# Flamingo kernel: rescheduling head products, layer-norm pieces and the attention-to-FFN hand-over across all engines

A Trainium2 kernel in raw Bass, reviewed for correctness before it was run.

## The reference

~~~python
import numpy as np
import jax
import jax.numpy as jnp
def _softmax(x, axis=-1):
    return jax.nn.softmax(x, axis=axis)
def _gelu(x):
    return jax.nn.gelu(x, approximate=True)
def _silu(x):
    return jax.nn.silu(x)
def _sigmoid(x):
    return jax.nn.sigmoid(x)
def _layernorm(x, axis=-1, eps=1e-05):
    m = jnp.mean(x, axis=axis, keepdims=True)
    v = jnp.var(x, axis=axis, keepdims=True)
    return (x - m) / jnp.sqrt(v + eps)
def _scatter_add(tgt, idx, src, axis=0):
    return tgt.at[idx].add(src)
def _segment_sum(src, seg, n):
    return jax.ops.segment_sum(src, seg, n)
kernel_name = 'mk_flamingo_gated_d2_seqx_r8_5139f5'
def setup_inputs(seed: int=0):
    np.random.seed(seed)
    _w = jnp.asarray
    def _rec_inputs():
        import jax
        import jax.numpy as jnp
        _rk = jax.random.key(seed)
        x = 7.22e-05 + 1 * jax.random.normal(jax.random.fold_in(_rk, 1), (4, 256, 256), jnp.float32)
        _lenS = 256 - jax.random.randint(jax.random.fold_in(_rk, 7), (4,), 0, max(1, 256 // 4) + 1, jnp.int32)
        _lenS2 = 256 - jax.random.randint(jax.random.fold_in(_rk, 8), (4,), 0, max(1, 256 // 4) + 1, jnp.int32)
        _ctx_1024P = jax.random.normal(jax.random.fold_in(_rk, 11), (4, 16, 128), jnp.float32)
        _ctx_1024c = jax.random.dirichlet(jax.random.fold_in(_rk, 511), 0.3 * jnp.ones((16,), jnp.float32), (4, 256))
        _ctx_1024t = jnp.einsum('bsk,bkd->bsd', _ctx_1024c, _ctx_1024P)
        _ctx_1024t = _ctx_1024t * jax.lax.rsqrt(jnp.mean(jnp.square(_ctx_1024t)) + 1e-12) * 0.953939
        ctx_1024 = 2.81802e-05 + 1.00001 * (_ctx_1024t + 0.3 * jax.random.normal(jax.random.fold_in(_rk, 611), (4, 256, 128), jnp.float32))
        _g = jax.random.normal(jax.random.fold_in(_rk, 9001), (2, 2), jnp.float32)
        _g = jnp.sign(_g) * jnp.maximum(jnp.abs(_g), 1.0) + (_g == 0) * 1.0
        g_xattn = _g[0]
        g_ffn = _g[1]
        return (x, ctx_1024, g_xattn, g_ffn)
    x, ctx_1024, g_xattn, g_ffn = _rec_inputs()
    def _L0_xattn_setup():
        import jax, jax.numpy as jnp
        import numpy as np
        key = jax.random.key(seed)
        ks = jax.random.split(key, 6)
        B, L, N, C, D = (8, 64, 256, 128, 128)
        return {'teacher_logits': jax.random.normal(ks[0], (B, L, N), dtype=jnp.float32), 'teacher_features': jax.random.normal(ks[1], (B, N, C), dtype=jnp.float32), 'Wq': jax.random.normal(ks[2], (D, C), dtype=jnp.float32) * (1.0 / np.sqrt(C)), 'bq': jnp.zeros((D,), dtype=jnp.float32), 'Wk': jax.random.normal(ks[3], (D, C), dtype=jnp.float32) * (1.0 / np.sqrt(C)), 'bk': jnp.zeros((D,), dtype=jnp.float32)}
    _L0_xattn_all = _L0_xattn_setup()
    _L0_xattn_in = {k: v for k, v in _L0_xattn_all.items() if k in ('Wq', 'bq', 'Wk', 'bk')}
    del _L0_xattn_all
    def _L0_ffn_setup():
        import jax, jax.numpy as jnp
        import numpy as np
        NUM_EXPERTS = 32
        TOP_K = 8
        THRESHOLD = 0.8
        HIDDEN = 256
        INTER = 96
        key = jax.random.key(seed)
        k1, k2, k3, k4 = jax.random.split(key, 4)
        hidden_states = jax.random.normal(k1, (2, 128, HIDDEN), jnp.float32)
        gate_weight = jax.random.normal(k2, (NUM_EXPERTS, HIDDEN), jnp.float32) * 0.02
        gate_up_proj = jax.random.normal(k3, (NUM_EXPERTS, 2 * INTER, HIDDEN), jnp.float32) * 0.02
        down_proj = jax.random.normal(k4, (NUM_EXPERTS, HIDDEN, INTER), jnp.float32) * 0.02
        return {'hidden_states': hidden_states, 'gate_weight': gate_weight, 'gate_up_proj': gate_up_proj, 'down_proj': down_proj}
    _L0_ffn_all = _L0_ffn_setup()
    _L0_ffn_in = {k: v for k, v in _L0_ffn_all.items() if k in ('gate_weight', 'gate_up_proj', 'down_proj')}
    del _L0_ffn_all
    def _L1_xattn_setup():
        import jax, jax.numpy as jnp
        import numpy as np
        EPS = 1e-05
        def rmsnorm(x, g, eps=EPS):
            var = jnp.mean(jnp.square(x), axis=-1, keepdims=True)
            return x * jax.lax.rsqrt(var + eps) * g
        key = jax.random.key(seed)
        ks = jax.random.split(key, 8)
        B, Sq, Skv = (2, 512, 64)
        dim, cdim, H, D = (256, 128, 16, 128)
        inner = H * D
        s = lambda f: 1.0 / np.sqrt(f)
        return {'hidden_states': jax.random.normal(ks[0], (B, Sq, dim), jnp.float32), 'encoder_hidden_states': jax.random.normal(ks[1], (B, Skv, cdim), jnp.float32), 'Wq': jax.random.normal(ks[2], (dim, inner), jnp.float32) * s(dim), 'Wk': jax.random.normal(ks[3], (cdim, inner), jnp.float32) * s(cdim), 'Wv': jax.random.normal(ks[4], (cdim, inner), jnp.float32) * s(cdim), 'Wo': jax.random.normal(ks[5], (inner, dim), jnp.float32) * s(inner), 'gq': jnp.ones((D,), jnp.float32), 'gk': jnp.ones((D,), jnp.float32)}
    _L1_xattn_all = _L1_xattn_setup()
    _L1_xattn_in = {k: v for k, v in _L1_xattn_all.items() if k in ('Wq', 'Wk', 'Wv', 'Wo', 'gq', 'gk')}
    del _L1_xattn_all
    def _L1_ffn_setup():
        import jax, jax.numpy as jnp
        import numpy as np
        HIDDEN = 256
        INTER = 704
        B, S = (2, 256)
        def _ternary(key, shape):
            return jax.random.randint(key, shape, -1, 2).astype(jnp.float32)
        key = jax.random.key(seed)
        ks = jax.random.split(key, 7)
        x = jax.random.normal(ks[0], (B, S, HIDDEN), dtype=jnp.float32)
        gate_w = _ternary(ks[1], (INTER, HIDDEN))
        up_w = _ternary(ks[2], (INTER, HIDDEN))
        down_w = _ternary(ks[3], (HIDDEN, INTER))
        gate_s = jax.random.uniform(ks[4], (INTER,), minval=0.01, maxval=0.1, dtype=jnp.float32)
        up_s = jax.random.uniform(ks[5], (INTER,), minval=0.01, maxval=0.1, dtype=jnp.float32)
        down_s = jax.random.uniform(ks[6], (HIDDEN,), minval=0.01, maxval=0.1, dtype=jnp.float32)
        return {'x': x, 'gate_w': gate_w, 'up_w': up_w, 'down_w': down_w, 'gate_s': gate_s, 'up_s': up_s, 'down_s': down_s}
    _L1_ffn_all = _L1_ffn_setup()
    _L1_ffn_in = {k: v for k, v in _L1_ffn_all.items() if k in ('gate_w', 'up_w', 'down_w', 'gate_s', 'up_s', 'down_s')}
    del _L1_ffn_all
    return {'x': x, 'ctx_1024': ctx_1024, 'g_xattn': g_xattn, 'g_ffn': g_ffn, 'L0_xattn_Wq': _L0_xattn_in['Wq'], 'L0_xattn_bq': _L0_xattn_in['bq'], 'L0_xattn_Wk': _L0_xattn_in['Wk'], 'L0_xattn_bk': _L0_xattn_in['bk'], 'L0_ffn_gate_weight': _L0_ffn_in['gate_weight'], 'L0_ffn_gate_up_proj': _L0_ffn_in['gate_up_proj'], 'L0_ffn_down_proj': _L0_ffn_in['down_proj'], 'L1_xattn_Wq': _L1_xattn_in['Wq'], 'L1_xattn_Wk': _L1_xattn_in['Wk'], 'L1_xattn_Wv': _L1_xattn_in['Wv'], 'L1_xattn_Wo': _L1_xattn_in['Wo'], 'L1_xattn_gq': _L1_xattn_in['gq'], 'L1_xattn_gk': _L1_xattn_in['gk'], 'L1_ffn_gate_w': _L1_ffn_in['gate_w'], 'L1_ffn_up_w': _L1_ffn_in['up_w'], 'L1_ffn_down_w': _L1_ffn_in['down_w'], 'L1_ffn_gate_s': _L1_ffn_in['gate_s'], 'L1_ffn_up_s': _L1_ffn_in['up_s'], 'L1_ffn_down_s': _L1_ffn_in['down_s']}
def reference(x, ctx_1024, g_xattn, g_ffn, L0_xattn_Wq, L0_xattn_bq, L0_xattn_Wk, L0_xattn_bk, L0_ffn_gate_weight, L0_ffn_gate_up_proj, L0_ffn_down_proj, L1_xattn_Wq, L1_xattn_Wk, L1_xattn_Wv, L1_xattn_Wo, L1_xattn_gq, L1_xattn_gk, L1_ffn_gate_w, L1_ffn_up_w, L1_ffn_down_w, L1_ffn_gate_s, L1_ffn_up_s, L1_ffn_down_s):
    import jax
    import jax.numpy as jnp
    def _L0_xattn_ref(teacher_logits, teacher_features, Wq, bq, Wk, bk):
        import jax, jax.numpy as jnp
        import numpy as np
        query = jnp.einsum('bnc,dc->bnd', teacher_features, Wq) + bq
        key = jnp.einsum('bnc,dc->bnd', teacher_features, Wk) + bk
        energy = jnp.einsum('bnd,bmd->bnm', query, key)
        attention = jax.nn.softmax(energy, axis=-1)
        x_m = jnp.einsum('bln,bmn->blm', teacher_logits, attention)
        return x_m
    def _L0_ffn_ref(hidden_states, gate_weight, gate_up_proj, down_proj):
        import jax, jax.numpy as jnp
        import numpy as np
        NUM_EXPERTS = 32
        TOP_K = 8
        THRESHOLD = 0.8
        HIDDEN = 256
        INTER = 96
        B, S, H = hidden_states.shape
        x = hidden_states.reshape(-1, H)
        logits = x @ gate_weight.T
        probs = jax.nn.softmax(logits.astype(jnp.float32), axis=-1).astype(logits.dtype)
        top_vals, top_idx = jax.lax.top_k(probs, TOP_K)
        renorm = top_vals / jnp.clip(jnp.sum(top_vals, axis=-1, keepdims=True), 1e-12)
        cum = jnp.cumsum(renorm, axis=-1)
        num_keep = jnp.minimum(jnp.sum((cum < THRESHOLD).astype(jnp.int32), axis=-1) + 1, TOP_K)
        active = jnp.arange(TOP_K)[None, :] < num_keep[:, None]
        rw = top_vals * active.astype(top_vals.dtype)
        rw = rw / jnp.clip(jnp.sum(rw, axis=-1, keepdims=True), 1e-12)
        combine = jnp.sum(jax.nn.one_hot(top_idx, NUM_EXPERTS, dtype=rw.dtype) * rw[..., None], axis=1)
        def body(acc, params):
            w_gu, w_d, ce = params
            gu = x @ w_gu.T
            g, u = jnp.split(gu, 2, axis=-1)
            h = jax.nn.silu(g) * u
            return (acc + h @ w_d.T * ce[:, None], None)
        out, _ = jax.lax.scan(body, jnp.zeros_like(x), (gate_up_proj, down_proj, combine.T))
        return out.reshape(B, S, H)
    def _L1_xattn_ref(hidden_states, encoder_hidden_states, Wq, Wk, Wv, Wo, gq, gk):
        import jax, jax.numpy as jnp
        import numpy as np
        EPS = 1e-05
        def rmsnorm(x, g, eps=EPS):
            var = jnp.mean(jnp.square(x), axis=-1, keepdims=True)
            return x * jax.lax.rsqrt(var + eps) * g
        B, Sq, _ = hidden_states.shape
        Skv = encoder_hidden_states.shape[1]
        D = gq.shape[0]
        H = Wq.shape[1] // D
        scale = 1.0 / np.sqrt(D)
        q = (hidden_states @ Wq).reshape(B, Sq, H, D)
        k = (encoder_hidden_states @ Wk).reshape(B, Skv, H, D)
        v = (encoder_hidden_states @ Wv).reshape(B, Skv, H, D)
        q = rmsnorm(q, gq)
        k = rmsnorm(k, gk)
        scores = jnp.einsum('bqhd,bkhd->bhqk', q, k) * scale
        attn = jax.nn.softmax(scores, axis=-1)
        out = jnp.einsum('bhqk,bkhd->bqhd', attn, v)
        out = out.reshape(B, Sq, H * D)
        return out @ Wo
    def _L1_ffn_ref(x, gate_w, up_w, down_w, gate_s, up_s, down_s):
        import jax, jax.numpy as jnp
        import numpy as np
        HIDDEN = 256
        INTER = 704
        B, S = (2, 256)
        def _ternary(key, shape):
            return jax.random.randint(key, shape, -1, 2).astype(jnp.float32)
        b, s, h = x.shape
        xf = x.reshape(b * s, h)
        g = jnp.einsum('th,ih->ti', xf, gate_w) * gate_s
        u = jnp.einsum('th,ih->ti', xf, up_w) * up_s
        hdn = jax.nn.silu(g) * u
        out = jnp.einsum('ti,hi->th', hdn, down_w) * down_s
        return out.reshape(b, s, -1)
    x = x + jnp.tanh(g_xattn[0]) * _L0_xattn_ref(_layernorm(x, axis=-1), ctx_1024, L0_xattn_Wq, L0_xattn_bq, L0_xattn_Wk, L0_xattn_bk)
    x = x + jnp.tanh(g_ffn[0]) * _L0_ffn_ref(_layernorm(x, axis=-1), L0_ffn_gate_weight, L0_ffn_gate_up_proj, L0_ffn_down_proj)
    x = x + jnp.tanh(g_xattn[1]) * _L1_xattn_ref(_layernorm(x, axis=-1), ctx_1024, L1_xattn_Wq, L1_xattn_Wk, L1_xattn_Wv, L1_xattn_Wo, L1_xattn_gq, L1_xattn_gk)
    x = x + jnp.tanh(g_ffn[1]) * _L1_ffn_ref(_layernorm(x, axis=-1), L1_ffn_gate_w, L1_ffn_up_w, L1_ffn_down_w, L1_ffn_gate_s, L1_ffn_up_s, L1_ffn_down_s)
    return x
_drawn_inputs = setup_inputs
def setup_inputs(seed=0):
    import zlib
    import numpy as np
    out = dict(_drawn_inputs(seed))
    spreads = {'g_ffn': (-1.0, 0.6),
     'L0_xattn_bq': (0.0, 0.1),
     'L0_xattn_bk': (0.0, 2.0),
     'L1_xattn_gq': (1.0, 0.6),
     'L1_xattn_gk': (1.0, 0.535)}
    factors = {'L0_ffn_gate_weight': 8.0, 'L0_ffn_gate_up_proj': 8.0, 'L0_ffn_down_proj': 8.0}
    for name, (base, spread) in spreads.items():
        noise = np.random.default_rng([zlib.crc32(name.encode()), seed]).standard_normal(out[name].shape)
        drawn = base * np.exp(spread * noise) if base else spread * noise
        out[name] = jnp.asarray(drawn.astype(out[name].dtype))
    for name, factor in factors.items():
        out[name] = (out[name] * factor).astype(out[name].dtype)
    return out
~~~

## The kernel before

This version passed the check below.

Parts that the change does not touch are left out, as marked.

~~~python
from contextlib import ExitStack
import concourse.bass as bass
from concourse import mybir
P = 128
BATCH, SEQ, DIM, CDIM = 4, 256, 256, 128
TOK = BATCH * SEQ
TILES = TOK // P
HALF = 512
HTILES = HALF // P
KT = DIM // P
OT_ = DIM // P
EXPERTS, TOPK, INTER = 32, 8, 96
THRESHOLD = 0.8
GROUP = 4
GROUPS = EXPERTS // GROUP
PARTS = INTER // 32
MW = 3 * DIM
HEADS, HD = 16, 128
FF = 704
FFT = FF // P
FFR = FF - FFT * P
EPS = 1e-5
# ... lines 23 to 26 left out
ALU = mybir.AluOpType
ACT = mybir.ActivationFunctionType
AX = mybir.AxisListType
BQ, BK, GQ, GK, DS, GS = 0, 1, 2, 3, 4, 6
US = GS + FFT
TAIL = US + FFT
NCOLS = TAIL + 1
# ... lines 34 to 40 left out
def flamingo(nc, x_d, ctxn_d, ctxT_d, w0_d, cols_d, tailg_d, tailu_d, gates_d, gw_d, moe_d,
             wq_d, wk_d, wv_d, wo_d, wff_d, w2t_d, out_d, comb_d):
    ctx = ExitStack()
    with ctx:
        base = (nc.sbuf_base + 31) // 32 * 32
        top = [0]
        def place(name, shape, dt=F32, at=None):
            size = 4 if dt != BF16 else 2
            for s in shape[1:]:
# ... lines 50 to 58 left out
        def sem(name):
            return ctx.enter_context(nc.semaphore(name))
        bank = [ctx.enter_context(nc.psum_tensor(f"bank{i}", [P, 512], F32)) for i in range(8)]
# ... lines 62 to 64 left out
        OT = [place(f"OT{h}", [P, OT_, HALF], at=lnat + h * 4096) for h in range(2)]
# ... lines 66 to 95 left out
        R = top[0]
# ... lines 97 to 99 left out
        A = place("A", [P, TILES, SEQ], at=phat + 16384)
        AT = place("AT", [P, BATCH, 2, SEQ], at=phat + 24576)
# ... lines 102 to 125 left out
        CE = place("CE", [P, GROUPS, TOK], at=phat)
# ... lines 127 to 166 left out
        WFT = 2 * FFT + 1 + FFT
# ... lines 168 to 172 left out
        S = {}
# ... lines 174 to 177 left out
        NIT = GROUPS * PARTS
# ... lines 179 to 213 left out
        def three(mm, out, wh_, wl_, mhi, mlo, start, stop):
            mm(out, wl_, mhi, start=start, stop=False, skip_group_check=True)
            mm(out, wh_, mhi, start=False, stop=False, skip_group_check=True)
            return mm(out, wh_, mlo, start=False, stop=stop, skip_group_check=True)
        def apart(engine, sem_, value):
            engine.wait_ge(sem_, value)
        def tile_cols(i, n=P):
            return slice(i * n, (i + 1) * n)
        LAST = 2 * HEADS - 1
        def all_heads(engine, step):
            for h in range(2):
                for N in ((0, 1), (HEADS, HEADS + 1))[h]:
                    step(N % HEADS, h, N % 2, N)
                with engine.Fori(1, HEADS // 2 - 2) as pair:
                    for par in range(2):
                        step(2 * pair + par, h, par, None)
                for N in range(h * HEADS + HEADS - 4, (h + 1) * HEADS):
                    step(N % HEADS, h, N % 2, N)
        def ahead(n, h, d):
            N = n + h * HEADS + d
            return (N % HEADS, N // HEADS, N) if isinstance(n, int) else (n + d, h, N)
        BACK = {HEADS - 4: (1, 0), HEADS - 3: (1, 1), 2 * HEADS - 4: (2, 0), 2 * HEADS - 3: (2, 1)}
        TURN = {HEADS - 2: (3, 0), HEADS - 1: (3, 1), 2 * HEADS - 2: (4, 0), 2 * HEADS - 1: (4, 1)}
        PIECE = 384
        HPB = (4, 5, 6, 7, 4, 5, 7, 7)
        block = ctx.enter_context(nc.Block())
        @block.sync
        def _(sp):
            sp.dma_start(ctxT[:], ctxT_d).then_inc(ld_ctxT, 16)
            sp.dma_start(w0[:], w0_d).then_inc(ld_ctxT, 16)
            sp.dma_start(cols[:, 0:TAIL], cols_d).then_inc(ld_small, 16)
            sp.dma_start(cols[0:FFR, TAIL:NCOLS], tailg_d).then_inc(ld_small, 16)
            sp.dma_start(cols[FFR:2 * FFR, TAIL:NCOLS], tailu_d).then_inc(ld_small, 16)
            sp.dma_start(gates[:], gates_d.partition_broadcast(P)).then_inc(ld_small, 16)
            for h in range(2):
                c = slice(h * HTILES, (h + 1) * HTILES)
                sp.dma_start(x[:, c, :], x_d.rearrange("(t p) d -> p t d", p=P)[:, c, :]).then_inc(ld_x[h], 16)
                c = tile_cols(h, HEADS * HD // 2)
# ... lines 252 to 254 left out
            def load_expert_tile(m, t, first):
                if not first:
                    apart(sp, ld_x[0], 16)
                    sp.wait_ge(w_lo, (m - 1) * PARTS + t + 1)
# ... lines 259 to 281 left out
            def load_ph(n, N):
                if not (isinstance(N, int) and N == 0):
                    apart(sp, ld_x[0], 16)
                    sp.wait_ge(omm, N)
                for dst, src in ((phhi, PHhi), (phlo, PHlo)):
                    sp.dma_start(f32(dst[:]), f32(src[:].rearrange("p h o -> p (h o)")[:, bass.ts(n, DIM)])).then_inc(ph_ld, 16)
            def head_loads(n, h, par, at):
# ... lines 289 to 291 left out
                if at == 0:
                    sp.wait_ge(p_lo, 4)
                load_ph(n, n + h * HEADS)
                if at == 1:
                    sp.wait_ge(p_lo, 8)
                if h == 0 and at is None:
                    c = bass.ts(n - 2, PIECE)
# ... lines 299 to 312 left out
        def _(pool):
# ... lines 314 to 328 left out
            ch = [1]
            def rstd_of(group):
                k, tt = group
                pool.wait_ge(ln_var, k + 1)
# ... lines 333 to 345 left out
            def key_scale(m, c):
                nc.gpsimd.tensor_tensor(rk[:, bass.ds(m, 1), c * 4:(c + 1) * 4].rearrange("p a b -> p (a b)"),
                                        kss[:, bass.ds(m, 1), c * 4:(c + 1) * 4].rearrange("p a b -> p (a b)"),
                                        mhalf[:, 0:4], ALU.pow).then_inc(rk_ok, 1)
            def key_squares(m, c, first=False):
                if not first:
                    pool.wait_ge(sq_sum, m * 4 + c)
                kv = kraw[:, bass.ds(m, 1), c * 512:(c + 1) * 512].rearrange("p a b -> p (a b)")
                nc.gpsimd.tensor_tensor(ksq[:], kv, kv, ALU.mult).then_inc(sq_ok, 1)
            def moe_pool(m, last=False):
                for t in range(PARTS):
                    it = m * PARTS + t
# ... lines 358 to 380 left out
            def norm_keys(n, H, N):
                nc.gpsimd.tensor_tensor(
                    kn[:], kraw[:, H * HTILES:(H + 1) * HTILES, bass.ts(n, HD)],
                    rk[:, H * HTILES:(H + 1) * HTILES, bass.ds(n, 1)].broadcast_to([P, HTILES, HD]),
                    ALU.mult).then_inc(kn_ok, 1)
            def query_scale(N, par):
                pool.wait_ge(q_ssout, N + 1)
                nc.gpsimd.tensor_tensor(qsc[par][:], qss[:], mhalf[:, 0:HTILES], ALU.pow).then_inc(q_sc, 1)
            def softmax_norm(N, par, b):
                pool.wait_ge(s_rec, 2 * N + b + 1)
                pm = Pm[par][:, b]
                nc.gpsimd.tensor_tensor(pm, pm, prec[par][:, b, :].unsqueeze(2).broadcast_to([P, 2, SEQ]),
                                        ALU.mult).then_inc(s_norm, 1)
            def query_weights_low(N):
                pool.wait_ge(wq_h, N + 1)
                nc.gpsimd.tensor_tensor(wqlo[:].rearrange("p a b -> p (a b)"), wqraw[:],
                                        f32(wqhi[:].rearrange("p a b -> p (a b)")), ALU.subtract).then_inc(wq_s, 1)
            def head_pool(n, h, par, at):
                N = n + h * HEADS
                if at is None or at + 2 <= LAST:
                    pool.wait_ge(kt_tr, N + 2)
                    norm_keys(*ahead(n, h, 2))
                softmax_norm(N, par, 0)
                if at != LAST:
                    query_scale(N + 1, 1 - par)
                softmax_norm(N, par, 1)
                if at is None or at + 2 <= LAST:
                    query_weights_low(N + 2)
                if h == 1 and at is None:
                    pool.wait_ge(ff_hi, n - 1)
                    flat = "p a b -> p (a b)"
                    c = bass.ts(n - 2, PIECE)
                    nc.gpsimd.tensor_tensor(wflo[:].rearrange(flat)[:, c], wff[:].rearrange(flat)[:, c],
                                            f32(wfhi[:].rearrange(flat)[:, c]), ALU.subtract).then_inc(ff_lo, 1)
                if at == 2 * HEADS - 4:
                    pool.wait_ge(ff_hi, 12)
                    nc.gpsimd.tensor_tensor(wflo2[:, 0, :], wff[:, WFT - 1, :], f32(wfhi[:, WFT - 1, :]),
                                            ALU.subtract).then_inc(ff_lo, 1)
                    pool.wait_ge(ff_lo, 11)
                    r = slice(FFR, 2 * FFR)
                    nc.gpsimd.tensor_tensor(wflo2[r, 1, :], wff[r, WFT, :], f32(wfhi[r, WFT, :]),
                                            ALU.subtract).then_inc(ff_lo, 1)
                    pool.wait_ge(ff_lo, 12)
                if at in BACK:
                    k, piece = BACK[at]
                    rstd_of((8 + 2 * k + piece, (k % 2) * HTILES + 2 * piece))
            pool.wait_ge(rk_ok, 4 * TILES)
            norm_keys(0, 0, 0)
            query_weights_low(0)
            query_weights_low(1)
            query_scale(0, 0)
            pool.wait_ge(kt_tr, 1)
            norm_keys(1, 0, 1)
            all_heads(pool, head_pool)
            for i in range(2):
                rstd_of((14 + i, HTILES + 2 * i))
        @block.scalar
        def _(s):
# ... lines 439 to 442 left out
            for h in range(2):
                s.wait_ge(proj, 2 * h + 1)
                act_(q0[:, tile_cols(h, HALF)], bank[h][:], ACT.Identity, bias=cols[:, BQ:BQ + 1]).then_inc(q0_out, 1)
            act_(tg[:], gates[:], ACT.Tanh).then_inc(tgr, 1)
            def key_weights_high(ck):
                s.wait_ge(ld_k[ck // 2], 16)
# ... lines 449 to 492 left out
            def split_high(it, t, m, free):
# ... lines 494 to 496 left out
                act_(whi[t][:], wraw[t][:], ACT.Copy).then_inc(w_hi, 1)
            def moe_act(m, first=False, last=False):
                for t in range(PARTS):
                    it = m * PARTS + t
# ... lines 501 to 505 left out
                    if not (last and t > 0):
                        nx = t + 2
                        split_high(it + 2, nx % PARTS, m + nx // PARTS, not start)
            for t in range(2):
                split_high(t, t, 0, False)
            for h in range(2):
                s.wait_ge(comb_tr, h + 1)
                act_(combT[:, tile_cols(h, HALF)], bank[1 + h][0:EXPERTS, :], ACT.Copy).then_inc(combT_out, 1)
            for h in range(2):
                activate(h, h, False)
            moe_act(0, first=True)
            with s.Fori(1, GROUPS - 1) as m:
                moe_act(m)
            moe_act(GROUPS - 1, last=True)
            def block_end(k, acc, scale):
                act_(OT[k % 2][:, 0, :], bank[acc][:], ACT.Copy, scale=scale).then_inc(ot_a, 1)
            for h in range(2):
                s.wait_ge(down, 2 * NIT - 1 + h)
                block_end(h, h, tg[:, 1:2])
            def head_product_high(j):
                s.wait_ge(pmm, j + 1)
                act_(PHhi[:, 2 * j:2 * j + 2, :].rearrange("p a b -> p (a b)"), bank[HPB[j]][:], ACT.Copy).then_inc(p_hi, 1)
            for j in range(4):
                head_product_high(j)
            act_(ctxhi[:], ctxn[:], ACT.Copy).then_inc(csp, 1)
            xt_high(2, (0, 2), 0)
            def keys_high(N):
                s.wait_ge(kt_tr, N + 1)
                act_(khi[:], bank[3][:], ACT.Copy, scale=gain[:, 0:1]).then_inc(k_hi, 1)
            def query_high(N):
                s.wait_ge(q_mm, N + 1)
                act_(qhi[:], bank[2][:], ACT.Copy).then_inc(q_hi, 1)
                act_(qsq[:], bank[2][:], ACT.Square).then_inc(q_sq, 1)
            def softmax_exp(N, par, b, first):
                s.wait_ge(s_bias, 2 * N + b + 1)
                if not first:
                    s.wait_ge(pt_tr, 2 * N - 3 + b)
                for i in range(2):
                    act_(Pm[par][:, b, i, :], bank[4 + b][:, tile_cols(i, SEQ)], ACT.Exp, bias=nbias[:, b, i:i + 1],
                         scale=qsc[par][:, 2 * b + i:2 * b + i + 1], accum_out=psumr[:, b, i:i + 1]).then_inc(s_exp, 1)
            def probs_high(N, b):
                s.wait_ge(pt_tr, 2 * N + b + 1)
# ... lines 548 to 551 left out
            def head_act(n, h, par, at):
                N = n + h * HEADS
                if at is None or at >= 2:
                    out_high(N - 2)
                if at != LAST:
                    keys_high(N + 1)
                softmax_exp(N, par, 0, at in (0, 1))
                if at in TURN:
                    k, kt = TURN[at]
                    xt_high(k, (2, 2), k % 2, [kt])
                if at == 0:
                    head_product_high(7)
                else:
                    probs_high(N - 1, 0)
                    probs_high(N - 1, 1)
                if at == HEADS + 1:
                    s.wait_ge(omm, HEADS)
                    block_end(2, 0, tg[:, 2:3])
                if at != LAST:
                    query_high(N + 1)
                softmax_exp(N, par, 1, at in (0, 1))
            keys_high(0)
            head_product_high(4)
            head_product_high(5)
            query_high(0)
            head_product_high(6)
            all_heads(s, head_act)
            out_high(LAST - 1)
            for b in range(2):
                probs_high(LAST, b)
            out_high(LAST)
            s.wait_ge(omm, 2 * HEADS)
            block_end(3, 0, tg[:, 2:3])
            def ff_act(H, i):
                k = H * (FFT + 1) + i
                G, U = 4 + 2 * (i % 2), 5 + 2 * (i % 2)
                s.wait_ge(f_g, k + 1)
                if k >= 2:
                    s.wait_ge(f_h, k - 1)
                if i < FFT:
                    act_(act[i % 2][:], bank[G][:], ACT.Silu, scale=cols[:, GS + i:GS + i + 1]).then_inc(f_silu, 1)
                else:
                    act_(act[i % 2][FFR:2 * FFR, :], bank[G][0:FFR, :], ACT.Silu,
                         scale=cols[0:FFR, TAIL:NCOLS]).then_inc(f_silu, 1)
            def ff_high(H, i):
                k = H * (FFT + 1) + i
                s.wait_ge(f_h, k + 1)
                if k >= 2:
                    s.wait_ge(f_down, k - 1)
                r = slice(0, P) if i < FFT else slice(FFR, 2 * FFR)
                act_(hidhi[i % 2][r, :], hid[i % 2][r, :], ACT.Copy).then_inc(f_hi, 1)
            for k in range(2 * (FFT + 1)):
                ff_act(k // (FFT + 1), k % (FFT + 1))
                ff_high(k // (FFT + 1), k % (FFT + 1))
                if k == 3:
                    xt_high(5, (2, 3), 1)
                if k == FFT + 1:
                    s.wait_ge(f_down, FFT + 1)
                    block_end(4, 0, dscale[:, 0:1])
            s.wait_ge(f_down, 2 * (FFT + 1))
            block_end(5, 0, dscale[:, 0:1])
        @block.vector
        def _(v):
            V = nc.vector
            ch = [0]
            def step(ins):
                ins.then_inc(vch, 1)
# ... lines 619 to 622 left out
            def ln_stats(tt):
# ... lines 624 to 629 left out
                settle()
            def ln_apply(k, tt):
                v.wait_ge(ln_rstd, k + 1)
                for t in (tt, tt + 1):
                    V.tensor_scalar(xln[:, t, :], x[:, t, :], mv[:, t, 0:1], rstd[:, t:t + 1],
                                    ALU.subtract, ALU.mult).then_inc(ln_out, 1)
            def xt_low(k, banks, half, kts=range(KT)):
                for kt in kts:
                    v.wait_ge(xt_hi, 2 * k + kt + 1)
                    c = tile_cols(half, HALF)
                    V.tensor_tensor(XTlo[:, kt, c], bank[banks[kt]][:], f32(XThi[:, kt, c]), ALU.subtract).then_inc(xt_lo, 1)
            v.wait_ge(ld_small, 64)
            step(V.scalar_tensor_tensor(out=gain[:], in0=cols[:, GQ:GQ + 1], scalar=float(HD) ** 0.5,
                                        in1=cols[:, GK:GK + 1], op0=ALU.mult, op1=ALU.mult))
            for h in range(2):
                v.wait_ge(proj, 2 * h + 2)
                V.tensor_scalar(k0[:, tile_cols(h, HALF)], bank[2 + h][:], cols[:, BK:BK + 1], None, ALU.add).then_inc(k0_out, 1)
            v.wait_ge(ld_x[0], 16)
            v.wait_ge(ld_x[1], 16)
            ln_stats(0)
            for b in range(BATCH):
                v.wait_ge(energy, b + 1)
                V.tensor_reduce(nmax[:, 2 * b:2 * b + 2], bank[4 + b][:].rearrange("p (i m) -> p i m", i=2), AX.X, ALU.max,
                                negate=True).then_inc(a_max, 1)
                if b:
                    ln_stats(2 * b)
            def normalise(b):
# ... lines 657 to 659 left out
                for i in range(2):
                    tt = 2 * b + i
                    V.tensor_scalar(A[:, tt, :], A[:, tt, :], rsum[:, tt:tt + 1], None, ALU.mult).then_inc(a_norm, 1)
            def add_mix(b):
                v.wait_ge(mix, b + 1)
# ... lines 665 to 759 left out
            def key_sums(m, c):
# ... lines 761 to 763 left out
                V.tensor_scalar(kss[:, bass.ds(m, 1), c * 4:(c + 1) * 4].rearrange("p a b -> p (a b)"), kst[:],
                                HD * EPS, None, ALU.add).then_inc(sq_sum, 1)
            def moe_vec(m, last=False):
                v.wait_ge(ce_ld, 16 * (m + 1))
                for t in range(PARTS):
# ... lines 769 to 778 left out
            moe_vec(GROUPS - 1, last=True)
            def block_end(k, acc, scale):
                V.tensor_scalar(OT[k % 2][:, 1, :], bank[acc][:], scale, None, ALU.mult).then_inc(ot_v, 1)
            def residual(k, i, b):
                tt = (k % 2) * HTILES + 2 * i
# ... lines 784 to 786 left out
                if k < 4:
                    v.wait_ge(x_new, 4 + 2 * k + i + 1)
                    ln_stats(tt)
            def ln_half(k):
                for i in range(2):
                    ln_apply(2 * k + 4 + i, (k % 2) * HTILES + 2 * i)
            for h in range(2):
                v.wait_ge(down, 2 * NIT - 1 + h)
                block_end(h, 2 + h, tg[:, 1:2])
            def head_product_low(j):
                v.wait_ge(p_hi, j + 1)
                ph = PHhi[:, 2 * j:2 * j + 2, :].rearrange("p a b -> p (a b)")
                pl = PHlo[:, 2 * j:2 * j + 2, :].rearrange("p a b -> p (a b)")
                V.tensor_tensor(pl, bank[HPB[j]][:], f32(ph), ALU.subtract).then_inc(p_lo, 1)
            def query_weights_high(N, ld):
                v.wait_ge(wq_ld, ld)
# ... lines 803 to 813 left out
            def query_squares(N):
                v.wait_ge(q_ss, N + 1)
                V.tensor_scalar(qss[:], bank[6][:, 0:HTILES], HD * EPS, None, ALU.add).then_inc(q_ssout, 1)
            def softmax_bias(N, par, b):
                v.wait_ge(s_mm, 2 * N + b + 1)
# ... lines 819 to 824 left out
            def softmax_recip(N, par, b):
                v.wait_ge(s_exp, 4 * N + 2 * b + 2)
                V.reciprocal(prec[par][:, b, :], psumr[:, b, :]).then_inc(s_rec, 1)
            def probs_low(N, b):
                v.wait_ge(pt_hi, 2 * N + b + 1)
                V.tensor_tensor(PTlo[:, b].rearrange("p a b -> p (a b)"), bank[6 + b][:],
                                f32(PThi[:, b].rearrange("p a b -> p (a b)")), ALU.subtract).then_inc(pt_lo, 1)
            def out_low(N):
                v.wait_ge(o_hi, N + 1)
                V.tensor_tensor(olo[:], bank[3][:], f32(ohi[:]), ALU.subtract).then_inc(o_lo, 1)
            flat = "p a b -> p (a b)"
            def head_vec(n, h, par, at):
                N = n + h * HEADS
                if at in (HEADS - 2, LAST - 1):
                    ln_half(TURN[at][0])
                if at is None or at >= 2:
                    out_low(N - 2)
                softmax_bias(N, par, 0)
                softmax_bias(N, par, 1)
                if at != LAST:
                    keys_low(N + 1)
                if at in BACK:
                    residual(*BACK[at], 2)
                if at in TURN:
                    k, kt = TURN[at]
                    xt_low(k, (2, 2), k % 2, [kt])
                if at == 0:
                    head_product_low(7)
                else:
                    probs_low(N - 1, 0)
                    probs_low(N - 1, 1)
                softmax_recip(N, par, 0)
                if at == HEADS + 1:
                    v.wait_ge(omm, HEADS)
                    block_end(2, 1, tg[:, 2:3])
                if at != LAST:
                    query_low(N + 1)
                    query_squares(N + 1)
                if at is None or at + 2 <= LAST:
                    query_weights_high(N + 2, 16 * (N + 3))
                if h == 1 and at is None:
                    v.wait_ge(ld_ff, 16 * 12)
                    c = bass.ts(n - 2, PIECE)
                    V.tensor_copy(wfhi[:].rearrange(flat)[:, c], wff[:].rearrange(flat)[:, c]).then_inc(ff_hi, 1)
                if at == 2 * HEADS - 4:
                    V.tensor_copy(wfhi[:, WFT - 1, :], wff[:, WFT - 1, :]).then_inc(ff_hi, 1)
                    V.tensor_copy(wfhi[FFR:2 * FFR, WFT, :], wff[FFR:2 * FFR, WFT, :]).then_inc(ff_hi, 1)
                softmax_recip(N, par, 1)
            query_weights_high(0, 16)
            residual(0, 0, 0)
            residual(0, 1, 2)
            head_product_low(0)
            ln_half(2)
            for j in range(1, 4):
                head_product_low(j)
            xt_low(2, (0, 2), 0)
            keys_low(0)
            head_product_low(4)
            head_product_low(5)
            query_low(0)
            query_weights_high(1, 32)
            head_product_low(6)
            query_squares(0)
            all_heads(v, head_vec)
            out_low(LAST - 1)
            for b in range(2):
                probs_low(LAST, b)
            out_low(LAST)
            v.wait_ge(omm, 2 * HEADS)
            block_end(3, 1, tg[:, 2:3])
            def ff_vec(H, i):
                k = H * (FFT + 1) + i
                G, U = 4 + 2 * (i % 2), 5 + 2 * (i % 2)
                if i < FFT:
                    v.wait_ge(f_u, H * FFT + i + 1)
                v.wait_ge(f_silu, k + 1)
                if k >= 2:
                    v.wait_ge(f_hi, k - 1)
                if i < FFT:
                    V.scalar_tensor_tensor(out=hid[i % 2][:], in0=bank[U][:], scalar=cols[:, US + i:US + i + 1],
                                           in1=act[i % 2][:], op0=ALU.mult, op1=ALU.mult).then_inc(f_h, 1)
                else:
                    r = slice(FFR, 2 * FFR)
                    V.scalar_tensor_tensor(out=hid[i % 2][r, :], in0=bank[G][r, :], scalar=cols[r, TAIL:NCOLS],
                                           in1=act[i % 2][r, :], op0=ALU.mult, op1=ALU.mult).then_inc(f_h, 1)
                v.wait_ge(f_hi, k + 1)
                r = slice(0, P) if i < FFT else slice(FFR, 2 * FFR)
                V.tensor_tensor(hidlo[i % 2][r, :], hid[i % 2][r, :], f32(hidhi[i % 2][r, :]), ALU.subtract).then_inc(f_lo, 1)
            for k in range(2 * (FFT + 1)):
                ff_vec(k // (FFT + 1), k % (FFT + 1))
                if k == 0:
                    residual(3, 0, 2)
                    residual(3, 1, 3)
                if k == 1:
                    ln_half(5)
                if k == 3:
                    xt_low(5, (2, 3), 1)
                if k == FFT + 1:
                    v.wait_ge(f_down, FFT + 1)
                    block_end(4, 1, dscale[:, 1:2])
                if k == FFT + 3:
                    residual(4, 0, 2)
                    residual(4, 1, 3)
            v.wait_ge(f_down, 2 * (FFT + 1))
            block_end(5, 1, dscale[:, 1:2])
            residual(5, 0, 4)
            residual(5, 1, 5)
        @block.tensor
        def _(pe):
            mm, tr = nc.tensor.matmul, nc.tensor.transpose
            pe.wait_ge(ld_ctxT, 32)
            for j in (0, 2, 1, 3):
                mm(bank[j][:], w0[:, tile_cols(j // 2)], ctxT[:, tile_cols(j % 2, HALF)],
                   start=True, stop=True).then_inc(proj, 1)
            for b in range(BATCH):
                pe.wait_ge(q0_out, b // 2 + 1)
# ... lines 941 to 945 left out
            def key_tiles(ck, tts, first):
                for tt in tts:
# ... lines 948 to 950 left out
                    three(mm, bank[first + tt % 4][:], ctxThi[:, c], ctxTlo[:, c], wkhi[:, bass.ts(ck, 512)],
                          wklo[:, bass.ts(ck, 512)], True, True).then_inc(kmm, 1)
            pe.wait_ge(csp_p, 2)
            key_tiles(0, range(TILES), 0)
# ... lines 955 to 993 left out
            for tt in range(TILES):
                pe.wait_ge(xt_lo, 2 if tt < HTILES else 4)
                for kt in range(KT):
                    ins = three(mm, bank[0][:, tile_cols(tt, EXPERTS)], XThi[:, kt, tile_cols(tt)], XTlo[:, kt, tile_cols(tt)],
# ... lines 998 to 1030 left out
            for j in range(4):
                mm(bank[j][:], zeros[:, 0:P], zeros[:], start=True, stop=False, skip_group_check=True)
            def moe_pe(m, last=False):
                for t in range(PARTS):
                    it = m * PARTS + t
# ... lines 1036 to 1040 left out
            with pe.Fori(0, GROUPS - 1) as m:
                moe_pe(m)
            moe_pe(GROUPS - 1, last=True)
            def block_back(k, i, b):
                pe.wait_ge(ot_a, k + 1)
                pe.wait_ge(ot_v, k + 1)
                for j in range(2):
                    for o in range(OT_):
                        ins = tr(bank[b][:, j * DIM + o * P:j * DIM + (o + 1) * P],
                                 OT[k % 2][:, o, tile_cols(2 * i + j)], ident[:])
                ins.then_inc(ot_tr, 1)
            def head_product(j):
                for i in range(2):
                    ins = mm(bank[HPB[j]][:, tile_cols(i, DIM)], wv[:, 2 * j + i, :], wo[:, 2 * j + i, :],
                             start=True, stop=True)
                ins.then_inc(pmm, 1)
            block_back(0, 0, 0)
            block_back(0, 1, 2)
            pe.wait_ge(ld_v, 32)
            pe.wait_ge(weighted, 2 * NIT)
            for j in range(4):
                head_product(j)
            pe.wait_ge(x_new, 6)
            xt_transpose(2, (0, 2), 0)
            def keys_T(N):
                pe.wait_ge(kn_ok, N + 1)
                for i in range(HTILES):
                    ins = tr(bank[3][:, tile_cols(i)], kn[:, i, :], ident[:])
                ins.then_inc(kt_tr, 1)
            def queries(N, H):
                pe.wait_ge(wq_s, N + 1)
                c = tile_cols(H, HALF)
                for kt in range(KT):
# ... lines 1074 to 1076 left out
            def query_squares(N):
                pe.wait_ge(q_sq, N + 1)
                for i in range(HTILES):
                    ins = mm(bank[6][:, i:i + 1], qsq[:, tile_cols(i)], ones[:], start=True, stop=True)
                ins.then_inc(q_ss, 1)
            def scores(N):
                pe.wait_ge(k_lo, N + 1)
                pe.wait_ge(q_lo, N + 1)
                for b in range(2):
                    if not (isinstance(N, int) and N == 0):
                        pe.wait_ge(s_exp, 4 * N - 2 + 2 * b)
                    kc = tile_cols(b, SEQ)
                    for i in range(2):
# ... lines 1090 to 1093 left out
            def at_last(N):
                return isinstance(N, int) and N == LAST
            def probs_T(N, par):
                for b in range(2):
                    pe.wait_ge(s_norm, 2 * N + b + 1)
# ... lines 1099 to 1105 left out
                    ins.then_inc(pt_tr, 1)
            def weighted_context(N, H):
                pe.wait_ge(k_lo, 2 * HEADS if isinstance(N, int) and N + 2 > LAST else N + 3)
                for b in range(2):
                    pe.wait_ge(pt_lo, 2 * N + b + 1)
# ... lines 1111 to 1114 left out
                ins.then_inc(av, 1)
            def head_output(N, last):
                pe.wait_ge(o_lo, N + 1)
                pe.wait_ge(ph_ld, 32 * (N + 1))
                for o in range(OT_):
                    ins = three(mm, bank[o][:], phhi[:, tile_cols(o)], phlo[:, tile_cols(o)], ohi[:], olo[:], False, last)
                ins.then_inc(omm, 1)
            def open_output():
                for o in range(OT_):
                    mm(bank[o][:], zeros[:, 0:P], zeros[:], start=True, stop=False, skip_group_check=True)
            def head_pe(n, h, par, at):
                N = n + h * HEADS
                scores(N)
                if at != LAST:
                    if at not in (0, 1):
                        pe.wait_ge(o_lo, N - 1)
                    keys_T(N + 1)
                if at not in (0, 1):
                    head_output(N - 2, at == HEADS + 1)
                if at in BACK:
                    block_back(*BACK[at], 2)
                if at in TURN:
                    k, kt = TURN[at]
                    xt_transpose(k, (2, 2), k % 2, [kt])
                if at == 0:
                    head_product(7)
                else:
                    probs_T(N - 1, 1 - par)
                if at in BACK:
                    k, piece = BACK[at]
                    pe.wait_ge(x_new, 4 + 2 * k + piece + 1)
                if at in TURN:
                    k, kt = TURN[at]
                    pe.wait_ge(xt_lo, 2 * k + kt + 1)
                if at != LAST:
                    queries(N + 1, ahead(n, h, 1)[1])
                if at != 0:
                    weighted_context(N - 1, ahead(n, h, -1)[1])
                if at != LAST:
                    query_squares(N + 1)
                if at == HEADS + 1:
                    pe.wait_ge(ot_a, 3)
                    pe.wait_ge(ot_v, 3)
                    open_output()
            pe.wait_ge(ot_a, 2)
            pe.wait_ge(ot_v, 2)
            keys_T(0)
            for j in (4, 5):
                pe.wait_ge(p_lo, j - 3)
                head_product(j)
            pe.wait_ge(xt_lo, 6)
            queries(0, 0)
            open_output()
            pe.wait_ge(p_lo, 4)
            head_product(6)
            query_squares(0)
            pe.wait_ge(csp, 2)
            pe.wait_ge(p_lo, 7)
            all_heads(pe, head_pe)
            head_output(LAST - 1, False)
            probs_T(LAST, 1)
            weighted_context(LAST, 1)
            head_output(LAST, True)
            def ff_gate_up(H, i):
                k = H * (FFT + 1) + i
                G, U = 4 + 2 * (i % 2), 5 + 2 * (i % 2)
                if k >= 2:
                    pe.wait_ge(f_h, k - 1)
                c = tile_cols(H, HALF)
                for j in range(2 if i < FFT else 1):
                    for kt in range(KT):
                        ins = three(mm, bank[(G, U)[j]][:], wfhi[:, 2 * i + j, tile_cols(kt)], wflo[:, 2 * i + j, tile_cols(kt)],
                                    XThi[:, kt, c], XTlo[:, kt, c], kt == 0, kt == KT - 1)
                    ins.then_inc((f_g, f_u)[j], 1)
            def ff_down(H, i):
                k = H * (FFT + 1) + i
                pe.wait_ge(f_lo, k + 1)
                r = slice(0, P) if i < FFT else slice(FFR, 2 * FFR)
                t = 2 * FFT + 1 + i
                for o in range(OT_):
                    low = wflo[:, t, tile_cols(o)] if i < FFT - 1 else wflo2[r, i - FFT + 1, tile_cols(o)]
                    ins = three(mm, bank[o][:], wfhi[r, t, tile_cols(o)], low,
                                hidhi[i % 2][r, :], hidlo[i % 2][r, :], i == 0, i == FFT)
                ins.then_inc(f_down, 1)
            pe.wait_ge(ff_lo, 12)
            ff_gate_up(0, 0)
            ff_gate_up(0, 1)
            pe.wait_ge(xt_lo, 10)
            block_back(3, 0, 2)
            block_back(3, 1, 3)
            for k in range(2 * (FFT + 1)):
                if k == FFT + 1:
                    pe.wait_ge(ot_a, 5)
                    pe.wait_ge(ot_v, 5)
                ff_down(k // (FFT + 1), k % (FFT + 1))
                if k + 2 < 2 * (FFT + 1):
                    if k + 2 == FFT + 1:
                        pe.wait_ge(xt_lo, 12)
                    ff_gate_up((k + 2) // (FFT + 1), (k + 2) % (FFT + 1))
                if k == 2:
# ... lines 1215 to 1221 left out
def kernel(**inputs):
# ... lines 1223 to 1226 left out
    T = np.ascontiguousarray
# ... lines 1228 to 1262 left out
    args = [nc.dram_tensor(k, v.shape, F32, kind="ExternalInput").ap() for k, v in arrays.items()]
    args.append(nc.dram_tensor("result", (TOK, DIM), F32, kind="ExternalOutput").ap())
    args.append(nc.dram_tensor("combine", (EXPERTS, TOK), F32, kind="Internal").ap())
# ... lines 1266 to 1269 left out
~~~

## The change

The change aims to shorten stalls at the seams of the second cross-attention. Head products 0 to 5 get six separate PSUM banks so that they can be issued back to back. The layer norm of each half is applied in two pieces, each one head after its residual, with `rstd_of` moved earlier on the pool engine. At the end, the first FFN gate/up products are interleaved with the last head's work, and the evacuation of block 3 moves behind the first FFN step.

~~~diff
--- before.py
+++ after.py
@@ -234,9 +234,9 @@
             return (N % HEADS, N // HEADS, N) if isinstance(n, int) else (n + d, h, N)
         BACK = {HEADS - 4: (1, 0), HEADS - 3: (1, 1), 2 * HEADS - 4: (2, 0), 2 * HEADS - 3: (2, 1)}
         TURN = {HEADS - 2: (3, 0), HEADS - 1: (3, 1), 2 * HEADS - 2: (4, 0), 2 * HEADS - 1: (4, 1)}
         PIECE = 384
-        HPB = (4, 5, 6, 7, 4, 5, 7, 7)
+        HPB = (3, 4, 5, 6, 7, 1, 7, 7)
         block = ctx.enter_context(nc.Block())
         @block.sync
         def _(sp):
             sp.dma_start(ctxT[:], ctxT_d).then_inc(ld_ctxT, 16)
@@ -400,8 +400,11 @@
                 if at is None or at + 2 <= LAST:
                     pool.wait_ge(kt_tr, N + 2)
                     norm_keys(*ahead(n, h, 2))
                 softmax_norm(N, par, 0)
+                if at in BACK:
+                    k, piece = BACK[at]
+                    rstd_of((8 + 2 * k + piece, (k % 2) * HTILES + 2 * piece))
                 if at != LAST:
                     query_scale(N + 1, 1 - par)
                 softmax_norm(N, par, 1)
                 if at is None or at + 2 <= LAST:
@@ -420,11 +423,8 @@
                     r = slice(FFR, 2 * FFR)
                     nc.gpsimd.tensor_tensor(wflo2[r, 1, :], wff[r, WFT, :], f32(wfhi[r, WFT, :]),
                                             ALU.subtract).then_inc(ff_lo, 1)
                     pool.wait_ge(ff_lo, 12)
-                if at in BACK:
-                    k, piece = BACK[at]
-                    rstd_of((8 + 2 * k + piece, (k % 2) * HTILES + 2 * piece))
             pool.wait_ge(rk_ok, 4 * TILES)
             norm_keys(0, 0, 0)
             query_weights_low(0)
             query_weights_low(1)
@@ -524,9 +524,9 @@
                 block_end(h, h, tg[:, 1:2])
             def head_product_high(j):
                 s.wait_ge(pmm, j + 1)
                 act_(PHhi[:, 2 * j:2 * j + 2, :].rearrange("p a b -> p (a b)"), bank[HPB[j]][:], ACT.Copy).then_inc(p_hi, 1)
-            for j in range(4):
+            for j in range(6):
                 head_product_high(j)
             act_(ctxhi[:], ctxn[:], ACT.Copy).then_inc(csp, 1)
             xt_high(2, (0, 2), 0)
             def keys_high(N):
@@ -570,19 +570,15 @@
                 if at != LAST:
                     query_high(N + 1)
                 softmax_exp(N, par, 1, at in (0, 1))
             keys_high(0)
-            head_product_high(4)
-            head_product_high(5)
             query_high(0)
             head_product_high(6)
             all_heads(s, head_act)
             out_high(LAST - 1)
             for b in range(2):
                 probs_high(LAST, b)
             out_high(LAST)
-            s.wait_ge(omm, 2 * HEADS)
-            block_end(3, 0, tg[:, 2:3])
             def ff_act(H, i):
                 k = H * (FFT + 1) + i
                 G, U = 4 + 2 * (i % 2), 5 + 2 * (i % 2)
                 s.wait_ge(f_g, k + 1)
@@ -602,8 +598,11 @@
                 act_(hidhi[i % 2][r, :], hid[i % 2][r, :], ACT.Copy).then_inc(f_hi, 1)
             for k in range(2 * (FFT + 1)):
                 ff_act(k // (FFT + 1), k % (FFT + 1))
                 ff_high(k // (FFT + 1), k % (FFT + 1))
+                if k == 0:
+                    s.wait_ge(omm, 2 * HEADS)
+                    block_end(3, 0, tg[:, 2:3])
                 if k == 3:
                     xt_high(5, (2, 3), 1)
                 if k == FFT + 1:
                     s.wait_ge(f_down, FFT + 1)
@@ -834,14 +833,15 @@
                 V.tensor_tensor(olo[:], bank[3][:], f32(ohi[:]), ALU.subtract).then_inc(o_lo, 1)
             flat = "p a b -> p (a b)"
             def head_vec(n, h, par, at):
                 N = n + h * HEADS
-                if at in (HEADS - 2, LAST - 1):
-                    ln_half(TURN[at][0])
                 if at is None or at >= 2:
                     out_low(N - 2)
                 softmax_bias(N, par, 0)
                 softmax_bias(N, par, 1)
+                if at is not None and at - 1 in BACK:
+                    k, piece = BACK[at - 1]
+                    ln_apply(8 + 2 * k + piece, (k % 2) * HTILES + 2 * piece)
                 if at != LAST:
                     keys_low(N + 1)
                 if at in BACK:
                     residual(*BACK[at], 2)
@@ -874,11 +874,12 @@
             residual(0, 0, 0)
             residual(0, 1, 2)
             head_product_low(0)
             ln_half(2)
-            for j in range(1, 4):
+            for j in range(1, 3):
                 head_product_low(j)
             xt_low(2, (0, 2), 0)
+            head_product_low(3)
             keys_low(0)
             head_product_low(4)
             head_product_low(5)
             query_low(0)
@@ -889,10 +890,8 @@
             out_low(LAST - 1)
             for b in range(2):
                 probs_low(LAST, b)
             out_low(LAST)
-            v.wait_ge(omm, 2 * HEADS)
-            block_end(3, 1, tg[:, 2:3])
             def ff_vec(H, i):
                 k = H * (FFT + 1) + i
                 G, U = 4 + 2 * (i % 2), 5 + 2 * (i % 2)
                 if i < FFT:
@@ -912,8 +911,10 @@
                 V.tensor_tensor(hidlo[i % 2][r, :], hid[i % 2][r, :], f32(hidhi[i % 2][r, :]), ALU.subtract).then_inc(f_lo, 1)
             for k in range(2 * (FFT + 1)):
                 ff_vec(k // (FFT + 1), k % (FFT + 1))
                 if k == 0:
+                    v.wait_ge(omm, 2 * HEADS)
+                    block_end(3, 1, tg[:, 2:3])
                     residual(3, 0, 2)
                     residual(3, 1, 3)
                 if k == 1:
                     ln_half(5)
@@ -1057,9 +1058,11 @@
             block_back(0, 0, 0)
             block_back(0, 1, 2)
             pe.wait_ge(ld_v, 32)
             pe.wait_ge(weighted, 2 * NIT)
-            for j in range(4):
+            pe.wait_ge(ot_a, 2)
+            pe.wait_ge(ot_v, 2)
+            for j in range(6):
                 head_product(j)
             pe.wait_ge(x_new, 6)
             xt_transpose(2, (0, 2), 0)
             def keys_T(N):
@@ -1136,15 +1139,16 @@
                 if at in TURN:
                     k, kt = TURN[at]
                     xt_transpose(k, (2, 2), k % 2, [kt])
                 if at == 0:
+                    pe.wait_ge(p_lo, 7)
                     head_product(7)
                 else:
                     probs_T(N - 1, 1 - par)
                 if at in BACK:
                     k, piece = BACK[at]
                     pe.wait_ge(x_new, 4 + 2 * k + piece + 1)
-                if at in TURN:
+                if at in TURN and at != LAST:
                     k, kt = TURN[at]
                     pe.wait_ge(xt_lo, 2 * k + kt + 1)
                 if at != LAST:
                     queries(N + 1, ahead(n, h, 1)[1])
@@ -1155,27 +1159,18 @@
                 if at == HEADS + 1:
                     pe.wait_ge(ot_a, 3)
                     pe.wait_ge(ot_v, 3)
                     open_output()
-            pe.wait_ge(ot_a, 2)
-            pe.wait_ge(ot_v, 2)
+            pe.wait_ge(p_lo, 1)
             keys_T(0)
-            for j in (4, 5):
-                pe.wait_ge(p_lo, j - 3)
-                head_product(j)
             pe.wait_ge(xt_lo, 6)
             queries(0, 0)
+            pe.wait_ge(p_lo, 6)
             open_output()
-            pe.wait_ge(p_lo, 4)
             head_product(6)
             query_squares(0)
             pe.wait_ge(csp, 2)
-            pe.wait_ge(p_lo, 7)
             all_heads(pe, head_pe)
-            head_output(LAST - 1, False)
-            probs_T(LAST, 1)
-            weighted_context(LAST, 1)
-            head_output(LAST, True)
             def ff_gate_up(H, i):
                 k = H * (FFT + 1) + i
                 G, U = 4 + 2 * (i % 2), 5 + 2 * (i % 2)
                 if k >= 2:
@@ -1196,11 +1191,16 @@
                     ins = three(mm, bank[o][:], wfhi[r, t, tile_cols(o)], low,
                                 hidhi[i % 2][r, :], hidlo[i % 2][r, :], i == 0, i == FFT)
                 ins.then_inc(f_down, 1)
             pe.wait_ge(ff_lo, 12)
+            pe.wait_ge(xt_lo, 10)
+            pe.wait_ge(s_exp, 4 * (LAST + 1))
             ff_gate_up(0, 0)
+            head_output(LAST - 1, False)
+            probs_T(LAST, 1)
+            weighted_context(LAST, 1)
             ff_gate_up(0, 1)
-            pe.wait_ge(xt_lo, 10)
+            head_output(LAST, True)
             block_back(3, 0, 2)
             block_back(3, 1, 3)
             for k in range(2 * (FFT + 1)):
                 if k == FFT + 1:
~~~

## The check

The check is the build for the chip, then a run in the instruction-level simulator with its race detector on. The run must end, and the outputs must be finite and agree with the reference within bounds. The ways it can end:

A. it passes
B. a data race: two accesses to the same memory (SBUF, PSUM or DRAM) that nothing orders, a PSUM bank conflict among them
C. a semaphore race: a wait that different increments can meet, or an increment or clear that is not ordered with a wait and can change what the wait sees
D. deadlock or hang: instructions wait on each other for ever, whether the build finds the cycle, the simulator stops, or the run times out
E. NaN or inf turns up in an output or on the way
F. wrong values: finite, but they differ from the reference by more than the check allows
G. a read of memory that was never written or still holds another tile's data, or an access out of bounds
H. the build refuses the kernel: no space, an operand or instruction that the hardware rules do not allow, or a check of the builder such as low-precision accumulation
I. the chip stops the program with an error

## The review, before the run

**Head-product banks (`HPB = (3, 4, 5, 6, 7, 1, 7, 7)`).**
- Banks 1 and 3 hold MoE down sums. They are read by `block_end(1, ...)` on ScalarE and VectorE, and PE now waits for `ot_a` 2 and `ot_v` 2 before `for j in range(6)`.
- Banks 4 to 7 are covered by PE's wait for `h_lo` in the last `down_half`, as before.
- Bank 3 is next written by `keys_T(0)`, after `p_lo` 1.
- Banks 1 (`open_output`), 7 (`head_product(6)`), 6 (`query_squares(0)`) and 4/5 (`scores(0)`) all follow `p_lo` 6.
- `head_product(7)` reuses bank 7 after `p_lo` 7. Banks 0 and 2 follow `xt_lo` 6. All safe.

**Prologue deadlock.** `p_lo` 6 needs `keys_low(0)`, which needs `keys_T(0)`. PE issues that earlier. ScalarE's six `head_product_high` calls need only `pmm`. No cycle.

**FFN seam.**
- `ff_gate_up(0, 0)` writes banks 4/5 after `s_exp` 4 * 32 = 128. Each head gives four increments, so the count is exact.
- `xt_lo` 10 covers `XThi`/`XTlo` and bank 2.
- `ff_gate_up(0, 1)` writes banks 6/7 after `weighted_context(31)`, which waited for `pt_lo` 64.
- `block_end(3)` follows `omm` 32 on both engines. `ff_down(0, 0)` comes behind `block_back(3)`, which waits for `ot_a`/`ot_v` 4.
- ScalarE reaches `block_end(3)` only after `f_h` 1, which PE's first gate/up product feeds. No cycle.
- `act`/`hid` are now written while `head_output(31)` may still read `ohi`, `olo`, `phhi` and `phlo`. Their placement is not shown, so an overlay there would be a second hazard.

**Pool order.** `rstd_of` after `softmax_norm(N, par, 0)` waits for `ln_var` from a residual that VectorE issues before `softmax_recip(N, par, 0)`. No deadlock.

**Layer-norm pieces: the least trusted place.**
- `OT[h]` is placed `at=lnat + h * 4096`, and each is 2 * 512 * 4 = 4096 bytes. Together they make 8192 bytes, the size of an `xln` of 8 tiles by 256 floats.
- The name and size say that `OT` lies over `xln`, although the defining lines are left out. The old code agrees: every `ln_half` came after both residuals of its half, so after both `block_back` pieces had read `OT`.
- Under that overlay, `xln` tiles 4 and 5 are exactly `OT[1][:, 0, 0:512]`. The pieces split `OT` by column across both `o` rows, while `xln` splits it by byte. So piece 0 of the norm does not touch only what piece 0 of `block_back` read.
- At head 13, VectorE runs `ln_apply(10, 4)` after the two `softmax_bias` calls and before `residual(1, 1, 2)`. It writes tiles 4 and 5.
- In the same head PE runs `scores(13)`, `keys_T(14)`, `head_output(11)`, then `block_back(1, 1, 2)`, which reads `OT[1][:, o, 256:512]`. For `o` = 0 that is tile 5.
- VectorE's visible waits before the write are `o_hi` 12, `s_mm` 28 and `ln_rstd` 11. All of them come from PE work at or before `scores(13)`. The `ot_tr` wait for piece 1 sits inside the later `residual`.
- Nothing therefore orders the read before the write. In the losing order, the transposed residual would take normalised rows in place of MoE output.
- The same pair occurs at head 29: `ln_apply(12, 0)` against `block_back(2, 1, 2)` over `OT[0]`.
- Piece 1 (heads 14 and 30) is safe because `residual(k, 1, 2)` has completed.

**Indices.** `8 + 2 * k + piece` gives 10 to 13, matching the old `ln_half(3)` and `ln_half(4)`. Tile offsets match too. Numerics are otherwise unchanged.

A 0.14, B 0.77, C 0.01, D 0.03, E 0.01, F 0.03, G 0.01, H 0.00, I 0.00

Forecast: B

## The result

The version failed with a data race.

~~~text
RaceCondition: Single-core race (core 0)
WRITE(xln_50) without proper synchronization with prior op READ(OT1_52) which is PE instruction #1815, but this WRITE is only synchronized with PE instructions through #1804.
Prior Instruction I-4137 :  PE Matmult wait:S[ot_v]>=2 out=[dt.float32@bank2_set:[[512, 128], [1, 128]]] in=[dt.float32@ident_62_set:[[128, 128], [1, 128]], dt.float32@OT1_52_set+256:[[1024, 128], [1, 128]]] start_tensor_calc=True stop_tensor_calc=True is_transpose=True tile_size=(128, 128) tile_position=(0, 0) 
Current Instruction I-2536 : DVE TensorScalarPtr out=[dt.float32@xln_50_set+1280:[[2048, 128], [1, 256]]] in=[dt.float32@x_49_set+1280:[[2048, 128], [1, 256]], dt.float32@mv_68_set+10:[[16, 128], [1, 1]], dt.float32@rstd_70_set+5:[[8, 128], [1, 1]]] op0=AluOpType.subtract reverse0=False op1=AluOpType.mult reverse1=False apply_transpose=False is_tensor_scalar_addr=False is_scalar_tensor_tensor=False is_tensor_tensor_scan=False negate_second_output=False  update:S[ln_out]++1
~~~

## The repair

A later version passed the same check. Against the failing version:

~~~diff
--- before.py
+++ after.py
@@ -832,25 +832,28 @@
                 v.wait_ge(o_hi, N + 1)
                 V.tensor_tensor(olo[:], bank[3][:], f32(ohi[:]), ALU.subtract).then_inc(o_lo, 1)
             flat = "p a b -> p (a b)"
             def head_vec(n, h, par, at):
                 N = n + h * HEADS
                 if at is None or at >= 2:
                     out_low(N - 2)
                 softmax_bias(N, par, 0)
                 softmax_bias(N, par, 1)
-                if at is not None and at - 1 in BACK:
-                    k, piece = BACK[at - 1]
-                    ln_apply(8 + 2 * k + piece, (k % 2) * HTILES + 2 * piece)
+                if at in TURN and TURN[at][1] == 0:
+                    k = TURN[at][0] - 2
+                    ln_apply(9 + 2 * k, (k % 2) * HTILES + 2)
                 if at != LAST:
                     keys_low(N + 1)
                 if at in BACK:
-                    residual(*BACK[at], 2)
+                    k, piece = BACK[at]
+                    residual(k, piece, 2)
+                    if piece:
+                        ln_apply(8 + 2 * k, (k % 2) * HTILES)
                 if at in TURN:
                     k, kt = TURN[at]
                     xt_low(k, (2, 2), k % 2, [kt])
                 if at == 0:
                     head_product_low(7)
                 else:
                     probs_low(N - 1, 0)
                     probs_low(N - 1, 1)
                 softmax_recip(N, par, 0)
~~~

## Which parts matter

Each of these was run through the same check:

- only the part of the repair at lines 841 to 843 (from `if at is not None and at - 1 in BACK:`) of the failing version: deadlocked ("DeadlockException: Deadlock detected! / simulate(): machine quiescent with 36 timeline(s) still parked — deadlock: /   core 0 I-1544: parked on SemWait { wait: SyncWait { sync_type: semaphore, id: 127, ant_name: Some("xt_tr"), wait_mode: sem_ge_imm, wait_value: Some(7), wait_reg: None }, receive_overhead_ns: 8 }")
- only the part of the repair at lines 847 to 847 (from `residual(*BACK[at], 2)`) of the failing version: failed with a data race, as before

## Why

**The fault.** It lies in these lines of `head_vec`:

`if at is not None and at - 1 in BACK:`
`ln_apply(8 + 2 * k + piece, (k % 2) * HTILES + 2 * piece)`

`BACK` maps head 12 to `(1, 0)` and head 13 to `(1, 1)`. At head 13 the new lines therefore call `ln_apply(10, 4)`, which writes `xln` tiles 4 and 5. The tool's write is `xln_50_set+1280`. As 1280 is 5 * 256, this is tile 5; `mv_68_set+10` and `rstd_70_set+5` agree.

The read is `OT1_52_set+256` into the start of bank 2. That is `block_back(1, 1, 2)` with `j` = 0 and `o` = 0, whose columns start at `2 * i` tiles, or 256. Its printed wait, `S[ot_v]>=2`, fits `k` = 1.

`OT[1]` is placed at `lnat + 4096`. Its element 256 lies 1024 bytes further, at `lnat + 5120`. Element 1280 of `xln` is at byte 5120 of `xln`. The two coincide if `xln` starts at `lnat`. That line is left out, but the reported conflict and the matching offsets say so.

So the layer-norm result overlays the buffer that holds the previous block's output. The two are cut differently. `OT` piece 0 is columns 0 to 255 of both `o` rows, which are `xln` tiles 4 and 6. Norm piece 0 is tiles 4 and 5. Tile 5 is `OT[1][:, 0, 256:512]`, which still belongs to piece 1 of `block_back`.

**The order of events.** In head 13 the tensor engine issues `scores(13)`, `keys_T(14)`, `head_output(11)` and then `block_back(1, 1, 2)`. VectorE's latest visible wait on that work before the write is `s_mm` 28, from `scores(13)`. After it come 4 transposes and 6 matmuls, then the reading transpose. If only matmuls and transposes are counted, that is 11 instructions, exactly the step from #1804 to #1815. The wait that would cover the read belongs to `residual(1, 1, 2)`, which stands later in `head_vec`.

The version before called `ln_half(3)` at head 14, after both residuals of the half.

**The repair.** `ln_apply(8 + 2 * k, (k % 2) * HTILES)` now follows `residual(k, piece, 2)` when `piece` is 1. That residual consumes the transposes of `block_back(1, 1, 2)`, so the read is finished before tile 5 is written. This cures the fault: the order is real.

The other new call, `ln_apply(9 + 2 * k, ...)` at heads 14 and 30, puts piece 1 where the failing version already had it. What matters in that hunk is that the early piece 0 call is gone.

The runs of parts agree:
- With only the later call added, the early write stays and the race stays.
- With only the first hunk, piece 0 is never normalised and `ln_out` is two increments short for that half. The parked wait, `xt_tr` at 7, is 2 * 3 + 0 + 1, the first transpose of half 3. In code order, `xt_transpose(3, ...)` on the tensor engine at head 14 should wait for `ln_out`. VectorE has passed the place for piece 0 by then and has no later call to supply it. `xt_high(3, ...)`, apparently the parked waiter, then never sees `xt_tr` 7. The waits inside `xt_transpose` and `xt_high` are left out, so this chain is inferred.

Both hunks are needed: one removes the early call, the other puts it back later.

The new `HPB`, the moved `rstd_of`, the FFN seam and the moved `block_end(3, ...)` stand unchanged in the passing version and have nothing to do with the fault.

**Not settled.** Head 29 has the same shape, `ln_apply(12, 0)` against `block_back(2, 1, 2)`. The tool's message names one race, and that pair was not run alone. Whether the write would have overtaken the read in time is not shown either.

## On a chip

It could do harm: the Trainium skill's architecture overview says that the engines run in parallel and order themselves only through semaphores, and that unsynchronised access to shared memory is a real hazard. If the write came first, `block_back(1, 1, 2)` would, for `o` = 0, transpose normalised rows in place of MoE output, and the residual for `x` tiles 6 and 7 would be finite but wrong. Whether the timing would allow it is not shown.

## The review in hindsight

The review was right in letter, place and mechanism. The step that decided it was to infer from `at=lnat + h * 4096` and the sizes that `OT` lies over `xln`, and then to compare the two cuts: "The pieces split `OT` by column across both `o` rows, while `xln` splits it by byte." That turned a harmless-looking split of a layer norm into a conflict on tile 5.

It then listed VectorE's waits before the write and found that all stop at `scores(13)`, while the covering `ot_tr` wait is "inside the later `residual`". The tool's message names the same tile and the same read. It also cleared piece 1 for the right reason, which the repair confirms by leaving piece 1 at heads 14 and 30. The possible overlay of `act` and `hid`, raised as a second hazard, did not matter: the passing version keeps that code.

## What to carry to other kernels

When a step on an overlaid buffer is split into pieces, check that every byte which a piece of the new writer covers has been released by all of its old readers, whichever piece they belong to. A split by columns in one layout and by tiles in the other can give different byte sets. Write out the byte range of each piece, and find, ahead of the write, the wait on the writing engine that covers the last read of those bytes. When such a call is moved, move it whole: dropping it starves its semaphore, and adding a second call leaves the first race in place.
